# A change to a kernel

A Trainium2 kernel in raw Bass. Each change is traced through the code before it is run; then its result is given, and at the end why.

## The inputs

From the reference program:

~~~python
kernel_name = 'mk_decoder_preln_d2_seqx_r8_d6f03a'
~~~

The reference program's inputs, by name, type and shape:

~~~text
x: float32 [32, 56, 128]
ctx_1024: float32 [32, 1500, 128]
L0_attn_Wq: float32 [128, 128]
L0_attn_Wk: float32 [128, 128]
L0_attn_Wv: float32 [128, 128]
L0_attn_rel_table: float32 [255, 16]
L0_attn_gamma: float32 [128]
L0_attn_beta: float32 [128]
L0_xattn_Wq: float32 [128, 1024]
L0_xattn_bq: float32 [1024]
L0_xattn_Wk: float32 [128, 1024]
L0_xattn_bk: float32 [1024]
L0_xattn_Wv: float32 [128, 1024]
L0_xattn_bv: float32 [1024]
L0_xattn_Wo: float32 [1024, 128]
L0_xattn_bo: float32 [128]
L0_ffn_Wg: float32 [128, 8]
L0_ffn_W1: float32 [8, 128, 512]
L0_ffn_b1: float32 [8, 512]
L0_ffn_W2: float32 [8, 512, 128]
L0_ffn_b2: float32 [8, 128]
L1_attn_k1: float32 [16, 128]
L1_attn_k2: float32 [16, 128]
L1_attn_k3: float32 [16, 128]
L1_attn_a1: float32 [16, 64, 1]
L1_attn_a2: float32 [16, 64, 1]
L1_attn_b1: float32 [16, 64, 1]
L1_attn_b2: float32 [16, 64, 1]
L1_attn_c: float32 [16, 64, 1]
L1_attn_value_weight: float32 [16, 128, 64]
L1_attn_output_weight: float32 [16, 128, 64]
L1_xattn_Wq: float32 [128, 128]
L1_xattn_Wk: float32 [128, 128]
L1_xattn_Wv: float32 [128, 128]
L1_xattn_Wo: float32 [128, 128]
L1_ffn_shared_gate: float32 [256, 128]
L1_ffn_shared_up: float32 [256, 128]
L1_ffn_shared_down: float32 [128, 256]
L1_ffn_gate_w: float32 [8, 128, 256]
L1_ffn_up_w: float32 [8, 128, 256]
L1_ffn_down_w: float32 [8, 256, 128]
L1_ffn_router_w: float32 [8, 128]
L1_ffn_routing_bias: float32 [8]
~~~

## The kernel

This version passes the check below. Parts that the changes do not touch are left out, as marked.

~~~python
import numpy as np
import concourse.bass as bass
from contextlib import ExitStack
from concourse import mybir
ALU = mybir.AluOpType
ACT = mybir.ActivationFunctionType
F32 = mybir.dt.float32
BF16 = mybir.dt.bfloat16
F16 = mybir.dt.float16
AX = mybir.AxisListType.X
B, S, D, H = 32, 56, 128, 16
NT = 16
TP = NT * 128
SK = 1500
KT, NK = 125, 12
# ... lines 16 to 20 left out
    def wait_ge(self, sem, n):
        if self.had.get(id(sem), 0) < n:
            self.had[id(sem)] = n
            self.e.wait_ge(sem, n)
class Signal:
    def __init__(self, sem, base, step):
        self.sem, self.base, self.step = sem, base, step
# ... lines 28 to 33 left out
        if engine in self.parts:
            self.parts[engine](e, w)
def decoder(nc, a, out):
    with ExitStack() as ctx:
# ... lines 38 to 40 left out
        def signal(name, total, step=1):
            if name not in sems:
                sems[name] = [ctx.enter_context(nc.semaphore(name)), 0]
            s = Signal(sems[name][0], sems[name][1], step)
            sems[name][1] += total * step
            return s
        ps = ctx.enter_context(nc.psum_tensor("ps", [128, 8, 512], F32))
# ... lines 48 to 57 left out
        def mem(n, dt=F32):
            w = n if dt == F32 else (n + 1) // 2
            place["used"] += w
            assert place["used"] <= ARENA_WORDS, place["used"]
            o = place["used"] - w if place["low"] else ARENA_WORDS - place["used"]
            v = ARENA[:, o:o + w]
            return v if dt == F32 else v.bitcast(dt)
        ln_sum, ln_var, ln_eps = signal("ln_sum", 96), signal("ln_var", 96), signal("ln_eps", 96)
        ln_inv, ln_x, ln_t, ln_out = (signal("ln_" + n, 96) for n in ("inv", "x", "t", "out"))
# ... lines 67 to 114 left out
        free = [None] * 8
# ... lines 116 to 136 left out
        def l0_attn():
# ... lines 138 to 157 left out
            q_mm, k_mm, q_cp, k_cp = (signal(n, 4) for n in ("q_mm", "k_mm", "q_cp", "k_cp"))
            doubled, v_mm, v_cp = signal("doubled", 8), signal("v_mm", 8), signal("v_cp", 8)
            heads_p, heads_d, scored = signal("heads_p", 16), signal("heads_d", 16), signal("scored", 16)
            maxed, shifted, exped = signal("maxed", 16), signal("shifted", 16), signal("exped", 16)
# ... lines 162 to 165 left out
            ring, at = 0, {}
# ... lines 167 to 185 left out
            def pe(e, w):
# ... lines 187 to 209 left out
                for n in range(4):
                    bq, bk = 2 + 2 * (n % 2), 3 + 2 * (n % 2)
                    sl = slice(512 * n, 512 * n + 512)
# ... lines 213 to 349 left out
            def pool(e, w):
# ... lines 351 to 365 left out
                for t in range(NT + 4):
# ... lines 367 to 376 left out
                    if 0 <= v < NT:
                        w.wait_ge(*gb_in(2))
                        w.wait_ge(*post_y(v + 1))
                        e.tensor_tensor(y[:, v % 2, :], y[:, v % 2, :], gam, ALU.mult).then_inc(post_g.sem, 1)
                        w.wait_ge(*post_g(v + 1))
                        e.tensor_tensor(y[:, v % 2, :], y[:, v % 2, :], bet, ALU.add).then_inc(post_b.sem, 1)
                        w.wait_ge(*post_b(v + 1))
                        e.tensor_tensor(XR[:, v, :], XR[:, v, :], y[:, v % 2, :], ALU.add).then_inc(added.sem, 1)
# ... lines 385 to 387 left out
        def l0_xattn():
# ... lines 389 to 416 left out
            q_mm, k_mm, q_cp, k_cp = (signal(n, NT) for n in ("q_mm", "k_mm", "q_cp", "k_cp"))
            v_mm, v_cp = signal("v_mm", B), signal("v_cp", B)
            scored, maxed, shifted, exped = (signal(n, 16) for n in ("scored", "maxed", "shifted", "exped"))
# ... lines 420 to 429 left out
            def prep_dve(e, w):
                w.wait_ge(*xw_in(len(loads)))
                e.tensor_scalar(mskb, msk, 8.0, None, ALU.mult).then_inc(consts.sem, 1)
                w.wait_ge(*id_in(1))
                e.tensor_copy(idb, ident[:, :]).then_inc(consts.sem, 1)
            def pe(e, w):
# ... lines 436 to 443 left out
                def keys(t):
# ... lines 445 to 450 left out
                def values(t):
# ... lines 452 to 459 left out
                def scores(t):
# ... lines 461 to 465 left out
                    w.wait_ge(*k_cp(t + 1))
# ... lines 467 to 474 left out
                def turn(t):
# ... lines 476 to 532 left out
            def dve(e, w):
                def queries(t):
# ... lines 535 to 537 left out
                    e.tensor_tensor(qT[:, t % 2], ps[:, Q_BANK:Q_BANK + 2, :].rearrange("p g (c n) -> p (g c) n", c=4),
                                    bq.unsqueeze(2).broadcast_to([128, 8, 128]), ALU.add).then_inc(q_cp.sem, 1)
                def keys(t):
# ... lines 541 to 543 left out
                    e.tensor_tensor(kT[:, t % 2].rearrange("p (g c) b k -> p g c (b k)", g=2),
                                    ps[:, K_BANK:K_BANK + 2, 0:448].rearrange("p g (c n) -> p g c n", c=4),
                                    bk_.rearrange("p (g c) -> p g c", g=2).unsqueeze(3).broadcast_to([128, 2, 4, 112]),
                                    ALU.add).then_inc(k_cp.sem, 1)
# ... lines 548 to 551 left out
                for t in range(NT + 2):
                    i = t % 3
                    Ei = E[:, i, :, :, 0:56]
                    if t < NT:
# ... lines 556 to 562 left out
                        e.tensor_tensor(Ei, sv, mx[:, i].unsqueeze(3).broadcast_to([128, 8, 2, 56]),
                                        ALU.subtract).then_inc(shifted.sem, 1)
                    if t + 1 < NT:
                        queries(t + 1)
                    if t < NT:
                        w.wait_ge(*exped(t + 1))
                        e.tensor_reduce(sm[:, i], Ei, AX, ALU.add).then_inc(summed.sem, 1)
# ... lines 570 to 575 left out
                    if 1 <= t <= NT:
                        w.wait_ge(*added(t))
                        w.wait_ge(*projected(t))
                        e.tensor_tensor(XR[:, t - 1, :], ps[:, O_BANK, 0:128], XR[:, t - 1, :], ALU.add).then_inc(joined.sem, 1)
                        w.wait_ge(*joined(t))
                        ln_stats(e, w, 2, t - 1)
            def act(e, w):
                def values(t):
                    if t >= 2:
                        w.wait_ge(*applied(2 * t - 2))
                    for b in range(2):
                        w.wait_ge(*v_mm(2 * t + b + 1))
                        e.copy(V[0:120, t % 2, b, :], ps[0:120, V_BANK + b, :]).then_inc(v_cp.sem, 1)
                w.wait_ge(*xb_mm(1))
                e.copy(xb, ps[:, 0, 0:128]).then_inc(xb_cp.sem, 1)
                values(0)
                for t in range(NT + 2):
# ... lines 593 to 599 left out
                    if t < NT:
                        w.wait_ge(*shifted(t + 1))
                        e.activation(E[:, t % 3, :, :, 0:56], E[:, t % 3, :, :, 0:56], ACT.Exp, bias=0.0, scale=0.125) \
                            .then_inc(exped.sem, 1)
# ... lines 604 to 614 left out
            def pool(e, w):
                w.wait_ge(*xb_cp(1))
                for t in range(NT):
                    e.tensor_tensor(XR[:, t, :], XR[:, t, :], xb, ALU.add).then_inc(added.sem, 1)
                for t in range(NT + 1):
                    if t < NT:
# ... lines 621 to 623 left out
                        e.tensor_tensor(Ei, Ei, rc[:, i].rearrange("p c r -> p (c r)").unsqueeze(2).broadcast_to([128, 16, 56]),
                                        ALU.mult).then_inc(divided.sem, 1)
# ... lines 626 to 629 left out
        def top2(e, w, L, M, t1, t8, L2, rev, best, key):
# ... lines 631 to 633 left out
            for k in range(2):
# ... lines 635 to 638 left out
                e.tensor_tensor(t8, t8, r8, ALU.mult).then_inc(best.sem, 1)
# ... lines 640 to 645 left out
                if k == 0:
                    e.tensor_scalar(t8, M[0], -3e38, None, ALU.mult).then_inc(best.sem, 1)
                    w.wait_ge(*best(c + 1))
                    e.tensor_tensor(L2, t8, L, ALU.add).then_inc(best.sem, 1)
# ... lines 650 to 653 left out
        def experts(xT, ne, nchunk, up, down, hT, W, bias, gate, sg, weighted, chore, hidden_zero):
# ... lines 655 to 719 left out
            def dve(e, w):
                for k in range(len(jobs) + 1):
                    if k < len(jobs) and gate:
# ... lines 723 to 725 left out
                        for c in range(nchunk):
# ... lines 727 to 732 left out
                            e.tensor_tensor(hv, o2, g, ALU.mult).then_inc(hidden.sem, 1)
# ... lines 734 to 738 left out
                    for t in range(4):
# ... lines 740 to 743 left out
                        if weighted(x):
                            e.scalar_tensor_tensor(XR[:, tile, :], o, W[:, tile, x:x + 1], XR[:, tile, :],
                                                   ALU.mult, ALU.add).then_inc(summed.sem, 1)
                        else:
                            e.tensor_tensor(XR[:, tile, :], o, XR[:, tile, :], ALU.add).then_inc(summed.sem, 1)
# ... lines 749 to 759 left out
        def l0_ffn():
# ... lines 761 to 763 left out
            b1 = mem(32).rearrange("p (e c) -> p e c", e=8)
# ... lines 765 to 788 left out
            x_pe, x_dve, x_act, x_pool, _ = experts(
# ... lines 790 to 843 left out
            def dve(e, w):
# ... lines 845 to 850 left out
                e.tensor_tensor(G, L, b8(t2), ALU.subtract).then_inc(gates.sem, 1)
                w.wait_ge(*gate_exp(1))
                e.tensor_reduce(t2, G, AX, ALU.add).then_inc(gates.sem, 1)
# ... lines 854 to 856 left out
                e.tensor_tensor(G, G, b8(t2), ALU.mult).then_inc(gates.sem, 1)
                top2(e, w, L, (M1, M2), t1, t8, L2, rev, best, 0)
                for k in range(2):
                    e.tensor_scalar(Mb[k], (M1, M2)[k], val, None, ALU.mult).then_inc(picked.sem, 1)
                for k in range(2):
# ... lines 862 to 865 left out
                    e.tensor_tensor((K1, K2)[k], (K1, K2)[k], (M1, M2)[k], ALU.mult).then_inc(kept.sem, 1)
                w.wait_ge(*kept(4))
                e.tensor_tensor(K1, K1, K2, ALU.add).then_inc(kept.sem, 1)
                e.tensor_tensor(t8, M1, M2, ALU.add).then_inc(weigh.sem, 1)
                w.wait_ge(*weigh(1))
                e.tensor_tensor(t8, t8, G, ALU.mult).then_inc(weigh.sem, 1)
                w.wait_ge(*weigh(2))
                e.tensor_reduce(t3, t8, AX, ALU.add).then_inc(weigh.sem, 1)
                w.wait_ge(*weigh(3))
                e.tensor_scalar(t3, t3, 1e-9, None, ALU.add).then_inc(weigh.sem, 1)
# ... lines 876 to 878 left out
                e.tensor_tensor(W, G, b8(t3), ALU.mult).then_inc(weigh.sem, 1)
                w.wait_ge(*weigh(6))
                e.tensor_tensor(W, W, K1, ALU.mult).then_inc(weighed.sem, 1)
                for n in range(4):
                    w.wait_ge(*b2_mm(n + 1))
                    e.tensor_tensor(XR[:, 4 * n:4 * n + 4, :], ps[:, 5 + n % 2, :].rearrange("p (t n) -> p t n", t=4),
                                    XR[:, 4 * n:4 * n + 4, :], ALU.add).then_inc(b2_add.sem, 1)
                w.wait_ge(*b2_add(4))
                x_dve(e, w)
            def act(e, w):
                w.wait_ge(*gates(2))
                e.activation(G, G, ACT.Exp, bias=0.0, scale=1.0).then_inc(gate_exp.sem, 1)
                for n in range(4):
                    w.wait_ge(*w_turn(n + 1))
                    e.copy(wT[0:8, 512 * n:512 * n + 512], ps[0:8, 3 + n % 2, :]).then_inc(w_cp.sem, 1)
# ... lines 894 to 899 left out
        def l1_attn():
# ... lines 901 to 939 left out
            def chore_dve(e, w, i):
# ... lines 941 to 944 left out
                if part == 0:
                    w.wait_ge(*a1_in(len(loads)))
                    w.wait_ge(*a2_in(3 + 2 * r))
                    e.scalar_tensor_tensor(ar, A_, nv, ar, ALU.mult, ALU.add).then_inc(angle.sem, 1)
                    w.wait_ge(*angle(5 * r + 1))
                    e.tensor_scalar(ai, ar, 1.0 / TWO_PI, 12582912.0, ALU.mult, ALU.add).then_inc(angle.sem, 1)
                    w.wait_ge(*angle(5 * r + 2))
                    e.tensor_scalar(ai, ai, 12582912.0, None, ALU.subtract).then_inc(angle.sem, 1)
                elif part == 1:
                    w.wait_ge(*angle(5 * r + 3))
                    e.scalar_tensor_tensor(ar, ai, -6.28125, ar, ALU.mult, ALU.add).then_inc(angle.sem, 1)
                    w.wait_ge(*angle(5 * r + 4))
                    e.scalar_tensor_tensor(ar, ai, -(TWO_PI - 6.28125), ar, ALU.mult, ALU.add).then_inc(angle.sem, 1)
                    w.wait_ge(*angle(5 * r + 5))
                    e.tensor_scalar(ar, ar, 3.1415925, -3.1415925, ALU.min, ALU.max).then_inc(p2_clip.sem, 1)
                else:
                    w.wait_ge(*sine(r + 1))
                    e.tensor_tensor(ar, ar, C_, ALU.mult).then_inc(total.sem, 1)
                    w.wait_ge(*total(2 * r + 1))
                    e.tensor_reduce(Pk, h16(ar), AX, ALU.add).then_inc(total.sem, 1)
# ... lines 965 to 970 left out
            def pe(e, w):
# ... lines 972 to 994 left out
                def turn(t):
# ... lines 996 to 1024 left out
            def dve(e, w):
                w.wait_ge(*total(4))
                e.tensor_scalar(P2, P2, 20.0, -20.0, ALU.min, ALU.max).then_inc(p2_clip.sem, 1)
                for t in range(NT + 4):
                    if t < NT:
# ... lines 1030 to 1033 left out
                        e.tensor_tensor(zi[:, 0:16], ps[:, Z_BANK, 0:16], P1, ALU.add).then_inc(z_step.sem, 1)
# ... lines 1035 to 1039 left out
                    if t < NT:
# ... lines 1041 to 1044 left out
                        e.tensor_tensor(h16(U[:, t % 2]), h16(Vs[:, t % 3]), wide(zi[:, 0:16]), ALU.mult).then_inc(u_mul.sem, 1)
                    u = t - 1
                    if 0 <= u < NT:
# ... lines 1048 to 1051 left out
                        e.tensor_tensor(zi[:, 32:48], zi[:, 32:48], P2, ALU.mult).then_inc(d_step.sem, 1)
                        w.wait_ge(*d_step(6 * u + 1))
                        w.wait_ge(*runz_mm(u + 1))
                        e.tensor_tensor(den, ps[:, Z_BANK, 64:80], zi[:, 32:48], ALU.mult).then_inc(d_step.sem, 1)
                        w.wait_ge(*d_step(6 * u + 2))
                        e.tensor_tensor(den, den, zi[:, 16:32], ALU.add).then_inc(d_step.sem, 1)
# ... lines 1058 to 1060 left out
                        e.tensor_tensor(zi[:, 16:32], zi[:, 16:32], den, ALU.mult).then_inc(d_step.sem, 1)
                        e.tensor_tensor(zi[:, 32:48], zi[:, 32:48], den, ALU.mult).then_inc(d_step.sem, 1)
# ... lines 1063 to 1066 left out
                        e.tensor_tensor(h16(O[:, u % 2]), ps[:, 3:5, :].rearrange("p b (h k) -> p (b h) k", h=8),
                                        wide(zi[:, 32:48]), ALU.mult).then_inc(o_mul.sem, 1)
                    u = t - 3
                    if 0 <= u < NT:
                        w.wait_ge(*projected(u + 1))
                        e.tensor_tensor(XR[:, u, :], ps[:, X_BANK, 0:128], XR[:, u, :], ALU.add).then_inc(joined.sem, 1)
                        w.wait_ge(*joined(u + 1))
                        ln_stats(e, w, 4, u)
            def act(e, w):
                w.wait_ge(*p2_clip(3))
                e.activation(P2, P2, ACT.Exp, bias=0.0, scale=1.0).then_inc(p2_exp.sem, 1)
                for t in range(NT + 4):
                    if t < NT:
                        zi = z[:, t % 3, :]
                        w.wait_ge(*z_step(3 * t + 3))
                        e.activation(zi, zi, ACT.Exp, bias=0.0, scale=1.0).then_inc(z_exp.sem, 1)
# ... lines 1083 to 1085 left out
                        e.copy(Vs[:, t % 3].rearrange("p (b n) -> p b n", b=2), ps[:, 0:2, :]).then_inc(v_cp.sem, 1)
# ... lines 1087 to 1096 left out
            def pool(e, w):
                for t in range(NT + 3):
                    u = t - 1
                    if 0 <= u < NT:
# ... lines 1101 to 1104 left out
                        e.tensor_tensor(h16(O2), h16(Vs[:, u % 3]), wide(z[:, u % 3, 16:32]), ALU.mult).then_inc(o2_mul.sem, 1)
                        w.wait_ge(*o_mul(u + 1))
                        w.wait_ge(*o2_mul(u + 1))
                        e.tensor_tensor(O[:, u % 2], O[:, u % 2], O2, ALU.add).then_inc(o_add.sem, 1)
# ... lines 1109 to 1111 left out
            return Stage(load=load, chore_dve=chore_dve, chore_act=chore_act, pe=pe, dve=dve, act=act, pool=pool,
                         end=lambda: [ln_t(80), ln_x(80), ln_out(80), ln_inv(80)])
        def l1_xattn():
            wq, wqr, wk, wv, wo = (mem(128) for _ in range(5))
            hm = mem(2)
            cos, sin = mem(SK), mem(SK)
            cq, sq = mem(64), mem(64)
# ... lines 1119 to 1126 stand in the diff
            Qh, Ql = mem(TP, BF16), mem(TP, BF16)
            QS = mem(4 * TP, BF16).rearrange("p (g n) -> p g n", g=4)
            Q0 = mem(2 * 448, BF16).rearrange("p (i g j s) -> p i g j s", i=2, g=4, j=2)
            Q1 = mem(2 * 448, BF16).rearrange("p (i n) -> p i n", i=2)
            NP_ = 4
            Pb = mem(NP_ * 896).rearrange("p (i n) -> p i n", i=NP_)
# ... lines 1133 to 1135 left out
            MS = mem(4 * 128).rearrange("p (g n) -> p g n", g=4)
# ... lines 1137 to 1142 left out
            loads = [(wq, a[p + "WqT"]), (wqr, a[p + "WqRT"]), (wk, a[p + "WkT"]), (wv, a[p + "WvT"]), (wo, a[p + "WoT"]), (hm, a["c_own"]), (cos, a["c_cos"]),
                     (sin, a["c_sin"]), (cq, a["c_cosq"]), (sq, a["c_sinq"])]
            loads += [(KS[r:r + 16].rearrange("p i g k -> p (i g k)"), a["c_ones"]) for r in (48, 112)]
            c1_in, qs_in = signal("c1_in", len(loads), 16), signal("qs_in", 6, 16)
            ctx_in = [signal("ctx_in%d" % i, (B + 2 - i) // 3, 16) for i in range(3)]
            ks_in = [signal("ks_in%d" % i, 6 * (B // 4), 16) for i in range(4)]
            ctx_of = lambda b: ctx_in[b % 3](b // 3 + 1)
            ks_of = lambda b: ks_in[b % 4](6 * (b // 4) + 6)
            kd_in = [signal("kd_in%d" % i, B, 16) for i in range(2)]
            kd_of = lambda b: kd_in[b % 2](2 * (b // 2) + 2)
            qd_in = signal("qd_in", 2, 16)
            KD = nc.dram_tensor("key_parts", [2, 2, 128, SK], BF16, kind="Internal").ap()
            QD = nc.dram_tensor("query_parts", [2, 128, TP], BF16, kind="Internal").ap()
# ... lines 1156 to 1164 stand in the diff
            shift_step, shift_t, q_full = signal("shift_step", 4 * B), signal("shift_t", B), signal("q_full", B)
            scored, exped = signal("scored", 2 * NK * B), signal("exped", 2 * NK * B)
            applied, owned = signal("applied", NK * B), signal("owned", B)
            o_mm, o_rc, o_div, o_t, o_cp = (signal("o_" + n, B) for n in ("mm", "rc", "div", "t", "cp"))
            projected, joined = signal("projected", NT), signal("joined", NT)
            def side(b):
                f = [[] for _ in range(NK)]
# ... lines 1172 to 1178 stand in the diff
                    for q in range(3):
                        f[6 + 2 * q].append(("values", b + 2, q))
                if b + 1 < B:
                    f[8].append(("full", b + 1))
# ... lines 1183 to 1195 stand in the diff
                    for ch in range(3):
                        yield ("keys", b, ch)
                    for ch in range(3):
                        yield from (("blend", b, ch), ("split", b, ch))
# ... lines 1200 to 1202 left out
                    if b < 2:
                        for q in range(3):
                            yield ("values", b, q)
                    if b == 1:
                        for k in range(12):
                            yield ("peak", 0, k)
# ... lines 1209 to 1212 left out
                for n in range(B * NK + 2):
                    b, kt = divmod(n, NK)
                    if n < B * NK:
                        yield ("score", b, kt)
                        if kt < 6 and b + 1 < B:
                            yield ("peak", b + 1, 6 + kt)
                        if kt >= 6 and b + 2 < B:
                            yield ("peak", b + 2, kt - 6)
                    if n >= 3 and n % 2:
                        yield ("apply", *divmod(n - 3, NK))
                        yield ("apply", *divmod(n - 2, NK))
                        if kt == 1:
                            yield ("own", b - 1)
# ... lines 1226 to 1241 stand in the diff
            def load(e, w):
                for dst, src in loads:
                    e.dma_start(dst, src).then_inc(c1_in.sem, 16)
                for b in range(3):
# ... lines 1246 to 1255 left out
            def sp(e, w):
                for k, src in enumerate((Qh, Ql)):
                    w.wait_ge(*q_split(k + 1))
                    e.dma_start(QD[k], src).then_inc(qd_in.sem, 16)
# ... lines 1260 to 1274 stand in the diff
                        for k, (src, made) in enumerate(((Kh, k_hi), (Kl, k_lo))):
                            w.wait_ge(*made(3 * b + 3))
                            e.dma_start(KD[b % 2, k], src).then_inc(kd_in[b % 2].sem, 16)
                        if b >= 4:
# ... lines 1279 to 1281 left out
                    elif step[0] == "values" and step[2] == 2 and step[1] + 3 < B:
# ... lines 1283 to 1286 left out
            def pe(e, w):
                w.wait_ge(*c1_in(len(loads)))
                for n in range(4):
                    sl = slice(512 * n, 512 * n + 512)
# ... lines 1291 to 1294 left out
                    e.matmul(ps[:, 1, :], wqr, xT[:, sl], start=True, stop=True).then_inc(q_mm.sem, 1)
                    free[0] = free[1] = q_step(3 * n + 2)
                for step in order():
                    kind, b = step[:2]
                    b1 = at.get(step)
                    if kind == "keys":
                        ch = step[2]
                        w.wait_ge(*ctx_of(b))
                        w.wait_ge(*free[b1])
# ... lines 1304 to 1306 left out
                    elif kind == "values":
                        q = step[2]
                        w.wait_ge(*ctx_of(b))
                        w.wait_ge(*free[b1])
                        for k in range(4):
                            kt = 4 * q + k
# ... lines 1313 to 1316 left out
                    elif kind == "peak":
                        g, ch = divmod(step[2], 3)
                        w.wait_ge(*ks_of(b))
                        w.wait_ge(*masked(b + 1))
                        for h in range(2):
                            w.wait_ge(*free[b1 + h])
# ... lines 1323 to 1327 left out
                        free[b1] = free[b1 + 1] = peaked(12 * b + step[2] + 1)
                    elif kind == "full":
                        w.wait_ge(*shift_step(4 * b + 4))
                        w.wait_ge(*free[b1])
                        for g in range(4):
                            m = e.transpose(ps[:, b1, 112 * g:112 * g + 112], MS[0:112, g, :], ident[0:112, 0:112])
                        m.then_inc(shift_t.sem, 1)
                        free[b1] = q_full(b + 1)
                    elif kind == "score":
                        kt = step[2]
                        n = NK * b + kt
# ... lines 1339 to 1352 stand in the diff
                                    m.then_inc(scored.sem, 1)
                    elif kind == "apply":
                        kt = step[2]
                        n = NK * b + kt
                        w.wait_ge(*blank(5))
                        w.wait_ge(*v_cp(3 * b + kt // 4 + 1))
                        w.wait_ge(*exped(2 * n + 2))
                        if kt == 0 and b:
                            w.wait_ge(*owned(b))
                        for x in range(8):
                            c, u = x % 4, x // 4
                            m = e.matmul(ps[32 * c:32 * c + 17, 3, 112 * u:112 * u + 112], V[0:KT, b % 3, kt, x, :],
# ... lines 1365 to 1368 left out
                    elif kind == "fold":
                        w.wait_ge(*owned(b + 1))
                        w.wait_ge(*free[b1])
# ... lines 1372 to 1375 left out
                    elif kind == "turn":
                        w.wait_ge(*free[b1])
                        w.wait_ge(*o_div(b + 1))
                        e.transpose(ps[:, b1, 0:56], Y[0:56, :], ident[0:56, 0:56]).then_inc(o_t.sem, 1)
                        free[b1] = o_cp(b + 1)
                    elif kind == "out":
                        t = step[1]
                        w.wait_ge(*free[b1])
                        w.wait_ge(*o_cp(2 * t + 2))
                        e.matmul(ps[:, b1, 0:128], YT[:, t % 2, :], wo, start=True, stop=True).then_inc(projected.sem, 1)
# ... lines 1386 to 1389 left out
            def dve(e, w):
# ... lines 1391 to 1398 left out
                for n in range(4):
                    sl = slice(512 * n, 512 * n + 512)
                    w.wait_ge(*q_mm(n + 1))
                    e.tensor_tensor(v8(Q[:, sl]), v8(ps[:, 0, :]), bc(cq), ALU.mult).then_inc(q_step.sem, 1)
                    if n:
                        w.wait_ge(*q_step(3 * n))
                    e.tensor_tensor(v8(Qt), v8(ps[:, 1, :]), bc(sq), ALU.mult).then_inc(q_step.sem, 1)
                    w.wait_ge(*q_step(3 * n + 2))
                    e.tensor_tensor(Q[:, sl], Q[:, sl], Qt, ALU.add).then_inc(q_step.sem, 1)
# ... lines 1408 to 1410 left out
                e.tensor_tensor(Ql, Q[:, :], Qh, ALU.subtract).then_inc(q_split.sem, 1)
                for step in order():
                    kind, b = step[:2]
                    b1 = at.get(step)
# ... lines 1415 to 1423 stand in the diff
                            w.wait_ge(*shift_step(4 * (b - 2) + 1))
                        w.wait_ge(*peak_mm(12 * b + step[2] + 1))
                        e.tensor_reduce(mxp[0:112, b % 2, 2 * g:2 * g + 2, ch], ps[0:112, b1:b1 + 2, 0:500], AX, ALU.max) \
                            .then_inc(peaked.sem, 1)
                    elif kind == "shift":
# ... lines 1429 to 1435 left out
                        hi, lo = (MS[0:112].rearrange("p g (t r) -> p g t r", t=2)[:, :, :, 48 + k] for k in range(2))
                        gt = lambda v: v[0:112, :].rearrange("p (g t) -> p g t", g=4)
                        e.tensor_copy(hi, gt(mxh)).then_inc(shift_step.sem, 1)
                        e.tensor_tensor(lo, gt(mx8), gt(mxh), ALU.subtract).then_inc(shift_step.sem, 1)
                    elif kind == "full":
                        if b >= 2:
                            w.wait_ge(*scored(2 * NK * (b - 1)))
                        w.wait_ge(*masked(b + 1))
                        w.wait_ge(*shift_t(b + 1))
                        e.tensor_tensor(Q1[:, b % 2, :], ps[:, b1, 0:448], Q0[:, b % 2].rearrange("p g j s -> p (g j s)"),
                                        ALU.add).then_inc(q_full.sem, 1)
# ... lines 1447 to 1458 left out
                    elif kind == "out":
                        t = step[1]
                        w.wait_ge(*projected(t + 1))
                        e.tensor_tensor(XR[:, t, :], ps[:, b1, 0:128], XR[:, t, :], ALU.add).then_inc(joined.sem, 1)
                    elif kind == "norm":
# ... lines 1464 to 1466 left out
            def act(e, w):
                w.wait_ge(*blank(5))
                for step in order():
                    kind, b = step[:2]
# ... lines 1471 to 1480 stand in the diff
                            w.wait_ge(*applied(NK * (b - 3) + 4 * q + 4))
                        w.wait_ge(*v_mm(3 * b + q + 1))
                        e.copy(V[0:KT, b % 3, 4 * q:4 * q + 4, :, 0:16],
                               ps[0:KT, b1, :].rearrange("p (k g n) -> p k g n", k=4, g=8)).then_inc(v_cp.sem, 1)
                    elif kind == "score":
                        kt = step[2]
                        n = NK * b + kt
                        if n >= NP_:
# ... lines 1489 to 1495 stand in the diff
                            w.wait_ge(*o_mm(b))
                        w.wait_ge(*applied(NK * b + NK))
                        e.copy(Om, ps[:, 3, 0:224]).then_inc(owned.sem, 1)
                    elif kind == "turn":
# ... lines 1500 to 1502 left out
                        w.wait_ge(*o_t(b + 1))
                        e.copy(YT[:, t % 2, 64 * (b % 2):64 * (b % 2) + 56], ps[:, b1, 0:56]).then_inc(o_cp.sem, 1)
                    elif kind == "finish":
                        w.wait_ge(*q_split(2))
# ... lines 1507 to 1533 stand in the diff
                        w.wait_ge(*qs_in(6))
                        if b >= 2:
# ... lines 1536 to 1543 stand in the diff
            wr, rb = mem(8), mem(8)
            wg = mem(9 * 256).rearrange("p (e f) -> p e f", e=9)
            wu = mem(9 * 256).rearrange("p (e f) -> p e f", e=9)
            wd = mem(9 * 256).rearrange("p (e c n) -> p e c n", e=9, c=2)
# ... lines 1548 to 1565 left out
            x_pe, x_dve, x_act, _, x_end = experts(
# ... lines 1567 to 1580 left out
            def dve(e, w):
                w.wait_ge(*f1_in(len(loads)))
                w.wait_ge(*routed(1))
                e.tensor_tensor(L, ps[:, 0, 0:128].rearrange("p (t e) -> p t e", t=NT),
                                rb.unsqueeze(1).broadcast_to([128, NT, 8]), ALU.add).then_inc(logits.sem, 1)
                w.wait_ge(*logit_exp(1))
                e.tensor_scalar(L, L, 1.0, None, ALU.add).then_inc(logits.sem, 1)
# ... lines 1588 to 1591 left out
                e.tensor_tensor(t8, M1, M2, ALU.add).then_inc(weigh.sem, 1)
                w.wait_ge(*weigh(1))
                e.tensor_tensor(W, L, t8, ALU.mult).then_inc(weigh.sem, 1)
                w.wait_ge(*weigh(2))
                e.tensor_reduce(t1, W, AX, ALU.add).then_inc(weigh.sem, 1)
# ... lines 1597 to 1599 left out
                e.tensor_tensor(W, W, t1.unsqueeze(2).broadcast_to([128, NT, 8]), ALU.mult).then_inc(weighed.sem, 1)
                w.wait_ge(*weighed(1))
                x_dve(e, w)
            def act(e, w):
                w.wait_ge(*logits(1))
                e.activation(L, L, ACT.Exp, bias=0.0, scale=-1.0).then_inc(logit_exp.sem, 1)
# ... lines 1606 to 1614 left out
        def program(engine, e, w):
            for k, s in enumerate(stages):
                if k:
                    for mark in stages[k - 1].parts["end"]():
                        w.wait_ge(*mark)
# ... lines 1620 to 1624 left out
        def on_sync(e):
# ... lines 1626 to 1629 left out
            for mark in stages[5].parts["end"]():
                w.wait_ge(*mark)
# ... lines 1632 to 1658 left out
def constants():
# ... lines 1660 to 1667 left out
    c["c_valid"] = valid.astype(np.float32)[:, None]
    c["c_causal"] = np.tile(np.where(np.arange(56)[None, :] <= q[:, None], 0.0, -1e10), (1, 8)).astype(np.float32)
    same = (p[:, None] // 64 == p[None, :] // 64) & valid[:, None] & valid[None, :]
    c["c_tri"] = (same & (p[:, None] <= p[None, :])).astype(np.float32)
    c["c_tristrict"] = (valid[:, None] & (p[:, None] < p[None, :])).astype(np.float32)
    c["c_rev"] = np.tile(8.0 - np.arange(8), (128, 1)).astype(np.float32)
    c["c_n"] = np.where(valid, np.linspace(0.0, 1.0, 56, dtype=np.float32)[np.minimum(q, 55)], 0)[:, None].astype(np.float32)
    inv = (1.0 / np.float32(10000.0) ** (np.arange(0, 8, 2, dtype=np.float32) / 8)).astype(np.float32)
    fr = np.outer(np.arange(SK, dtype=np.float32), inv).astype(np.float32)
    emb = np.concatenate([fr, fr], -1)
    cos, sin = np.cos(emb).T, np.sin(emb).T
# ... lines 1679 to 1685 stand in the diff
    c["c_ones"] = np.ones((16, 16 * SK), mybir.dt.np(BF16))
    return c
def kernel(**inputs):
    import numpy as _np
# ... lines 1690 to 1733 left out
~~~

## The check

Each version is built for the chip and then run in the instruction-level simulator with its race detector on. The run must end, and the outputs must be finite and agree with the reference within bounds. A version can fail by a data race, a semaphore race, a deadlock, NaN or inf, wrong values, a read of memory that it has not written, or a refusal by the build. The simulator fills memory that was never written with NaN and refuses most reads of bytes that still belong to an earlier tile.

## Change 1, to the kernel above

~~~diff
--- before.py
+++ after.py
@@ -1119,8 +1119,8 @@
             C = mem(3 * SK).rearrange("p (i k) -> p i k", i=3)
             KS = mem(4 * 4 * SK, BF16).rearrange("p (i g k) -> p i g k", i=4, g=4)
             V = mem(3 * NK * 136).rearrange("p (i t g n) -> p i t g n", i=3, t=NK, g=8)
-            NT_ = 4
-            T1, T2 = (mem(NT_ * 500).rearrange("p (i k) -> p i k", i=NT_) for _ in range(2))
+            T0, T1 = (mem(n * 500).rearrange("p (i k) -> p i k", i=n) for n in (2, 3))
+            T2 = mem(500)
             Kh, Kl = mem(SK, BF16), mem(SK, BF16)
             Q = XT[1]
             Qt = mem(512)
@@ -1156,9 +1156,8 @@
             blank = signal("blank", 5)
             q_mm, q_step, q_split = signal("q_mm", 4), signal("q_step", 12), signal("q_split", 2)
             k_mm = signal("k_mm", 3 * B)
-            sw_in = [signal("sw_in%d" % i, 2 * ((3 * B + NT_ - 1 - i) // NT_), 16) for i in range(NT_)]
-            sw_of = lambda n: sw_in[n % NT_](2 * (n // NT_) + 2)
-            k_cp, k_cos, k_sin, k_sum, k_hi, k_lo = (signal("k_" + n, 3 * B) for n in ("cp", "cos", "sin", "sum", "hi", "lo"))
+            k_cp, k_cos, k_sum, k_hi, k_lo = (signal("k_" + n, 3 * B) for n in ("cp", "cos", "sum", "hi", "lo"))
+            k_sin = signal("k_sin", 6 * B)
             masked = signal("masked", B)
             v_mm, v_cp = signal("v_mm", 3 * B), signal("v_cp", 3 * B)
             peak_mm, peaked = signal("peak_mm", 12 * B), signal("peaked", 12 * B)
@@ -1172,7 +1171,7 @@
                 if b + 3 < B:
                     for ch in range(3):
                         f[2 * ch].append(("keys", b + 3, ch))
-                        f[2 * ch + 3] += [("blend", b + 3, ch), ("split", b + 3, ch)]
+                        f[2 * ch + 1] += [("blend", b + 3, ch), ("split", b + 3, ch)]
                 if b + 1 < B:
                     f[6].append(("shift", b + 1))
                 if b + 2 < B:
@@ -1183,13 +1182,11 @@
                 if b + 3 < B:
                     f[10].append(("mask", b + 3))
                 if b >= 1:
-                    f[4].append(("fold", b - 1))
-                    f[6].append(("turn", b - 1))
-                    if b % 2 == 0:
-                        f[10].append(("out", b // 2 - 1))
-                        f[11].append(("norm", b // 2 - 1))
-                    elif b >= 3:
-                        f[2].append(("finish", b // 2 - 1))
+                    f[6].append(("fold", b - 1))
+                    f[10].append(("turn", b - 1))
+                if b >= 3 and b % 2:
+                    for kt, step in ((1, "out"), (3, "norm"), (5, "finish")):
+                        f[kt].append((step, (b - 3) // 2))
                 return f
             def order():
                 for b in range(3):
@@ -1226,16 +1223,17 @@
                     if n < B * NK:
                         yield from side(b)[kt]
                 yield from (("fold", B - 1), ("turn", B - 1), ("out", NT - 1), ("norm", NT - 1), ("finish", NT - 1))
-            at, turn, before = {}, 0, None
+            at, ring, pair = {}, 0, 0
             for step in order():
-                if before in ("keys", "values", "full") and step[0] in ("out", "full", "fold", "turn", "finish"):
-                    at[step] = 5 + 2 * (1 - turn)
-                elif step[0] in ("keys", "values", "peak", "full", "fold", "turn", "out", "finish"):
-                    at[step] = 4 + 2 * turn
-                    turn = 1 - turn
-                else:
-                    continue
-                before = step[0]
+                if step[0] == "peak":
+                    at[step] = 4 + 2 * (pair % 2)
+                    pair += 1
+                elif step[0] == "score":
+                    at[step] = ring % 3, (ring + 1) % 3
+                    ring += 2
+                elif step[0] in ("keys", "values", "full", "fold", "turn", "out", "finish"):
+                    at[step] = ring % 3
+                    ring += 1
             finishes = lambda t: ([t - 1] if t else []) + ([t] if t == NT - 1 else [])
             def fetch(e, w, b):
                 e.dma_start(C[:, b % 3, :], a["ctxT"][b]).then_inc(ctx_in[b % 3].sem, 16)
@@ -1260,15 +1258,7 @@
                 w.wait_ge(*qd_in(2))
                 stack(e, QS, QD, (0, 1, 0), qs_in)
                 for step in order():
-                    if step[0] == "keys":
-                        n = 3 * step[1] + step[2]
-                        x = n % NT_
-                        if n >= NT_:
-                            w.wait_ge(*k_sum(n - NT_ + 1))
-                        w.wait_ge(*k_cp(n + 1))
-                        for r in (0, 64):
-                            e.dma_start(T2[r:r + 64, x, :], T1[64 - r:128 - r, x, :]).then_inc(sw_in[x].sem, 16)
-                    elif step[0] == "split" and step[2] == 2:
+                    if step[0] == "split" and step[2] == 2:
                         b = step[1]
                         if b >= 2:
                             w.wait_ge(*ks_of(b - 2))
@@ -1339,14 +1329,13 @@
                         w.wait_ge(*ks_of(b))
                         w.wait_ge(*q_full(b + 1))
                         for h in range(2):
-                            u = (2 * n + h) % 3
-                            if free[u]:
-                                w.wait_ge(*free[u])
-                            free[u] = exped(2 * n + h + 1)
+                            if free[b1[h]]:
+                                w.wait_ge(*free[b1[h]])
+                            free[b1[h]] = exped(2 * n + h + 1)
                         for g in range(4):
                             for h in range(2):
                                 r = slice(64 * h, 64 * h + 64)
-                                m = e.matmul(ps[0:KT, (2 * n + h) % 3, 112 * g:112 * g + 112],
+                                m = e.matmul(ps[0:KT, b1[h], 112 * g:112 * g + 112],
                                              KS[r, b % 4, g, KT * kt:KT * kt + KT], Q1[r, b % 2, 112 * g:112 * g + 112],
                                              start=True, stop=True)
                                 if g == 3:
@@ -1415,9 +1404,11 @@
                     if kind == "blend":
                         ch = step[2]
                         n = 3 * b + ch
-                        T = T1[:, n % NT_, :]
-                        w.wait_ge(*sw_of(n))
-                        e.tensor_tensor(T, T, cos[:, 500 * ch:500 * ch + 500], ALU.mult).then_inc(k_cos.sem, 1)
+                        if n >= 3:
+                            w.wait_ge(*k_lo(n - 2))
+                        w.wait_ge(*k_cp(n + 1))
+                        e.tensor_tensor(T1[:, n % 3, :], T0[:, n % 2, :], cos[:, 500 * ch:500 * ch + 500], ALU.mult) \
+                            .then_inc(k_cos.sem, 1)
                     elif kind == "peak":
                         g, ch = divmod(step[2], 3)
                         if b >= 2:
@@ -1471,10 +1462,11 @@
                     b1 = at.get(step)
                     if kind == "keys":
                         n = 3 * b + step[2]
-                        if n >= NT_:
-                            w.wait_ge(*k_lo(n - NT_ + 1))
+                        if n >= 2:
+                            w.wait_ge(*k_cos(n - 1))
+                            w.wait_ge(*k_sin(2 * n - 2))
                         w.wait_ge(*k_mm(n + 1))
-                        e.copy(T1[:, n % NT_, :], ps[:, b1, 0:500]).then_inc(k_cp.sem, 1)
+                        e.copy(T0[:, n % 2, :], ps[:, b1, 0:500]).then_inc(k_cp.sem, 1)
                     elif kind == "values":
                         q = step[2]
                         if b >= 3:
@@ -1489,7 +1481,7 @@
                             w.wait_ge(*applied(n - NP_ + 1))
                         for h in range(2):
                             w.wait_ge(*scored(2 * n + h + 1))
-                            e.activation(Pb[0:KT, n % NP_, 448 * h:448 * h + 448], ps[0:KT, (2 * n + h) % 3, 0:448], ACT.Exp,
+                            e.activation(Pb[0:KT, n % NP_, 448 * h:448 * h + 448], ps[0:KT, b1[h], 0:448], ACT.Exp,
                                          bias=0.0, scale=1.0).then_inc(exped.sem, 1)
                     elif kind == "own":
                         if b:
@@ -1507,27 +1499,37 @@
                         for t in finishes(step[1]):
                             ln_copy(e, w, 5, t, b1)
             def pool(e, w):
+                between = []
                 for step in order():
                     kind, b = step[:2]
                     if kind == "blend":
                         ch = step[2]
                         n = 3 * b + ch
-                        x = n % NT_
+                        sl = slice(500 * ch, 500 * ch + 500)
                         w.wait_ge(*c1_in(len(loads)))
-                        w.wait_ge(*sw_of(n))
-                        e.tensor_tensor(T2[:, x, :], T2[:, x, :], sin[:, 500 * ch:500 * ch + 500], ALU.mult).then_inc(k_sin.sem, 1)
+                        w.wait_ge(*k_cp(n + 1))
+                        if n:
+                            w.wait_ge(*k_sum(n))
+                        for mark in between:
+                            w.wait_ge(*mark)
+                        between = []
+                        for u in range(2):
+                            r = 64 * u
+                            e.tensor_tensor(T2[r:r + 64, :], T0[64 - r:128 - r, n % 2, :], sin[64 - r:128 - r, sl], ALU.mult) \
+                                .then_inc(k_sin.sem, 1)
+                            w.wait_ge(*k_sin(2 * n + u + 1))
                         w.wait_ge(*k_cos(n + 1))
-                        w.wait_ge(*k_sin(n + 1))
-                        e.tensor_tensor(T1[:, x, :], T1[:, x, :], T2[:, x, :], ALU.add).then_inc(k_sum.sem, 1)
+                        e.tensor_tensor(T1[:, n % 3, :], T1[:, n % 3, :], T2, ALU.add).then_inc(k_sum.sem, 1)
                     elif kind == "split":
                         ch = step[2]
                         sl = slice(500 * ch, 500 * ch + 500)
                         if b:
                             w.wait_ge(*kd_of(b - 1))
                         w.wait_ge(*k_sum(3 * b + ch + 1))
-                        e.tensor_copy(Kh[:, sl], T1[:, (3 * b + ch) % NT_, :]).then_inc(k_hi.sem, 1)
+                        e.tensor_copy(Kh[:, sl], T1[:, (3 * b + ch) % 3, :]).then_inc(k_hi.sem, 1)
                         w.wait_ge(*k_hi(3 * b + ch + 1))
-                        e.tensor_tensor(Kl[:, sl], T1[:, (3 * b + ch) % NT_, :], Kh[:, sl], ALU.subtract).then_inc(k_lo.sem, 1)
+                        e.tensor_tensor(Kl[:, sl], T1[:, (3 * b + ch) % 3, :], Kh[:, sl], ALU.subtract).then_inc(k_lo.sem, 1)
+                        between.append(k_lo(3 * b + ch + 1))
                     elif kind == "mask":
                         w.wait_ge(*c1_in(len(loads)))
                         w.wait_ge(*blank(5))
@@ -1536,8 +1538,10 @@
                             w.wait_ge(*q_full(b - 1))
                         e.tensor_tensor(Q0[:, b % 2], QS[:, :, 64 * b:64 * b + 56].unsqueeze(2).broadcast_to([128, 4, 2, 56]),
                                         hm.unsqueeze(1).unsqueeze(3).broadcast_to([128, 4, 2, 56]), ALU.mult).then_inc(masked.sem, 1)
+                        between.append(masked(b + 1))
                     elif kind == "norm":
                         ln_power(e, w, 5, step[1])
+                        between.append(ln_inv(80 + step[1] + 1))
             return Stage(load=load, chore_pool=chore_pool, sp=sp, pe=pe, dve=dve, act=act, pool=pool,
                          end=lambda: [ln_t(96), ln_x(96), ln_out(96), ln_inv(96), joined(NT)])
         def l1_ffn():
@@ -1679,7 +1683,7 @@
     dim = 4 * (p // 64) + p // 8 % 4
     sgn = np.where(p < 64, -1.0, 1.0)[:, None]
     c["c_cos"] = cos[dim].astype(np.float32)
-    c["c_sin"] = (sin[dim] * sgn).astype(np.float32)
+    c["c_sin"] = (sin[dim] * -sgn).astype(np.float32)
     sc = 1.0 / np.sqrt(8)
     c["c_cosq"] = np.ascontiguousarray(cos[dim, :64] * sc).astype(np.float32)
     c["c_sinq"] = np.ascontiguousarray(sin[dim, :64] * sgn * sc).astype(np.float32)
~~~

### Trace

**Step 1. Inventory, hunk by hunk.**
- Buffers: T1, T2 of 4 slots x 500 words each become T0 (2 slots), T1 (3 slots), T2 (1 slot).
- Signals: `sw_in`/`sw_of` go; `k_sin` grows from 3B to 6B.
- `side`: blend/split move from kt 2ch+3 to 2ch+1; fold moves to kt 6, turn to 10; out/norm/finish move to kt 1/3/5 of odd b >= 3, t=(b-3)//2.
- `at`: peaks alternate between pairs 4-5 and 6-7; score takes two slots of a ring of banks 0..2, and keys, values, full, fold, turn, out, finish take one.
- `sp`: the half-swap DMAs go.
- PE and ACT scores use `b1[h]`.
- DVE blend reads T0 and writes T1; ACT keys writes T0.
- Pool blend: two 64-partition multiplies across halves, then an add; a `between` list of marks is waited.
- `c_sin` gets the opposite sign.

**Step 2. Space and counts.** T buffers go from 4000 to 3000 words, so this stage's use of the arena shrinks. Per n, `k_sin` gets two increments; 3B x 2 = 6B, matching the declaration. `sw_in` has no printed user left after the diff.

**Step 3. T0 reuse, two slots.** Keys n writes `T0[:, n % 2, :]` after `k_cos(n - 1)` and `k_sin(2 * n - 2)`. For n=2, slot 0 was read by DVE blend 0 (k_cos 1) and Pool blend 0 (k_sin 1 and 2). The waits are k_cos>=1 and k_sin>=2. For n=50 they are k_cos>=49 and k_sin>=98, which is the end of blend 48. Both readers of the slot are covered. Both blends wait `k_cp(n + 1)`, so the write precedes the reads.

**Step 4. T1 reuse, three slots.** Blend n writes slot n%3, last read by split n-3, whose `k_lo` is the (n-2)th: `w.wait_ge(*k_lo(n - 2))`. The `k_hi` read of that slot was itself waited before the `k_lo` instruction. The Pool add waits `k_cos(n + 1)`, and split waits `k_sum(3 * b + ch + 1)`. Every access to T1 has its semaphore.

**Step 5. T2, one slot, on Pool.** Does Pool program order have to carry anything across Q7 cores? The Trainium skill's GPSIMD page says that consecutive Pool instructions are no barrier between cores. Multiply u=0 writes T2[0:64] from T0[64:128]; u=1 writes T2[64:128] from T0[0:64]. After each comes `w.wait_ge(*k_sin(2 * n + u + 1))`, so both halves have landed before the add. The next n overwrites T2 only after `k_sum(n)`, the add of n-1. `between` additionally drains k_lo, masked and ln_inv. Ordered by semaphores throughout.

**Step 6. Operand legality.** Both inputs of each multiply start at 64-r, the same partition, and cover 64 rows; the output starts at r. All three are SBUF, and every shape is [64,500]. The quadrant rule concerns two inputs starting differently, and on VectorE. The Trainium skill does not say that a GpSimd output must start where its inputs do. Nothing printed shows a refusal; some doubt remains here.

**Step 7. Signs and values.** Old: row p got swapped value times sin[dim(p)]*sgn(p). New: row p reads row p±64 of both, with sin[dim(p±64)]*(-sgn(p±64)). Since -sgn(p±64) = sgn(p), the sign agrees. The dims of the halves differ by 4, but `emb = np.concatenate([fr, fr], -1)` makes those columns equal. `c_sinq` keeps its own sign. The product is the same.

**Step 8. The prologue, as a deadlock question.** For b=0, keys 0,1,2 precede all blends in order, yet ACT's keys 2 waits for blend 0. DVE has no keys step, so its blend 0 needs only k_cp(1). Pool blend 0 needs c1_in, k_cp(1) and k_cos(1). Both can finish while ACT waits. For b=1, keys 5 waits for blend 3; DVE blend 3 needs k_lo(1) and k_cp(4), both reachable. For b=2, keys 8 waits for blend 6, with the b=0 peaks ahead on DVE; those need PE, ks_of(0) and masked(1), not a later ACT step in the printed lines. Lines 1200-1202 and 1209-1212 are left out. No cycle appears.

**Step 9. Steady state.** Keys(b+3,ch) at kt 2ch waits on blend n-2, at least one kt back or in the previous b. Pool blend waits on earlier steps plus the same step's k_cp and k_cos. Score n on ACT needs applied(n-3): for n even, the applies at n-1 reached n-3; for n odd, those at n-2 reached n-4. PE's bank waits point at consumers of earlier steps. ACT, DVE, Pool and SP use the same order, so the waits point backwards.

**Step 10. The ring of banks.** Keys (0,0..2) take banks 0,1,2. Score takes e.g. (1,2); a following keys takes 0. Score waits `free[b1[h]]` and replaces it with `exped(2 * n + h + 1)`; full sets q_full, turn sets o_cp. ACT reads `ps[0:KT, b1[h], 0:448]`, the same tuple. Banks 0 and 1 start with `q_step(3 * n + 2)`, at the last trip q_step(11), after both bank reads. A finish with no t (finish 0) takes a slot without work, leaving the older valid mark. The setting lines for keys, values, fold, out and finish are left out, but they take `b1` in the printed parts. Peaks take whole pairs 4-5, 6-7 with `free[b1 + h]`; bank 3 stays with apply. No bank has two users.

**Step 11. Is free[2] set?** Keys (0,2) does `w.wait_ge(*free[b1])` unguarded, while score guards with `if free[...]`. If free[2] were None, the unpacking would raise while building. `free = [None] * 8` belongs to the decoder and outlives stages. The unguarded starts at banks 4 to 7 in the passing version show marks carried in from earlier stages, and l0_attn has `bq, bk = 2 + 2 * (n % 2), ...`, which uses bank 2. The line that sets free[2] is left out; this is a residual risk.

**Step 12. Fold, turn, out, norm, finish.** own(b-1) comes at kt 1, fold at 6, turn at 10. out(t) at b=2t+3, kt 1, needs turn(2t+1), which is at b=2t+2, kt 10: earlier. b=3 gives t=0 and b=31 gives t=14; the tail gives 15 after turn(31), so each t occurs once. YT slot t%2 is next written by turn(2t+4) at b=2t+5, after out(t). Norm follows out, and finish follows norm, as before. `ln_inv(80 + step[1] + 1)` reaches 96, the base of stage 5 plus 16.

**Step 13. The SP queue.** The swap DMAs leave together with their k_sum and k_cp waits; those guarded only T1 and T2. Split still waits `made(3 * b + 3)`, and Pool still waits `kd_of(b - 1)` before rewriting Kh. The earlier split at kt 5 waits, on the printed lines, only for earlier steps and for its own `k_hi` and `k_lo`.

**Step 14. Weighing.** No fault was followed to its end. The riskiest new access is the cross-half Pool multiply into the single T2, closed by `w.wait_ge(*k_sin(2 * n + u + 1))` and `w.wait_ge(*k_sum(n))`. Remaining doubts are free[2] and the shifted Pool output, either of which would be a build refusal. A pass is the forecast.

Verdict before the run: it passes the check (chance of passing: 79 in 100).

### Result

The version passed the check. It also gave the right result on a Trainium2 chip.

## Why change 1 passed

A near version failed with a data race:

~~~text
RaceCondition: Serialization hazard (Pool instruction with Q7 core 4 reading SBUF partitions 64-79 then Pool instruction with Q7 core 0 reading SBUF partitions 64-79): the earlier instruction is Pool instruction #271 and engine Pool is only synchronized with Pool instructions through #270 when the current instruction issues; two Q7 cores both reading, or both writing, the same 16 SBUF partitions at the same time can corrupt data and hang the Pool engine (seen on trn2 hardware). Make the Pool engine wait for the earlier instruction's completion before it issues the current one.
Earlier instruction:
[cut]
~~~

From that version to this one (the hunks that bear on the fault; 4 others are left out):

~~~diff
--- before.py
+++ after.py
@@ -1157,5 +1157,6 @@
             q_mm, q_step, q_split = signal("q_mm", 4), signal("q_step", 12), signal("q_split", 2)
             k_mm = signal("k_mm", 3 * B)
-            k_cp, k_cos, k_sin, k_sum, k_hi, k_lo = (signal("k_" + n, 3 * B) for n in ("cp", "cos", "sin", "sum", "hi", "lo"))
+            k_cp, k_cos, k_sum, k_hi, k_lo = (signal("k_" + n, 3 * B) for n in ("cp", "cos", "sum", "hi", "lo"))
+            k_sin = signal("k_sin", 6 * B)
             masked = signal("masked", B)
             v_mm, v_cp = signal("v_mm", 3 * B), signal("v_cp", 3 * B)
@@ -1466,5 +1465,5 @@
                         if n >= 2:
                             w.wait_ge(*k_cos(n - 1))
-                            w.wait_ge(*k_sin(n - 1))
+                            w.wait_ge(*k_sin(2 * n - 2))
                         w.wait_ge(*k_mm(n + 1))
                         e.copy(T0[:, n % 2, :], ps[:, b1, 0:500]).then_inc(k_cp.sem, 1)
@@ -1501,4 +1500,5 @@
                             ln_copy(e, w, 5, t, b1)
             def pool(e, w):
+                between = []
                 for step in order():
                     kind, b = step[:2]
@@ -1511,9 +1511,13 @@
                         if n:
                             w.wait_ge(*k_sum(n))
-                        for r in (0, 64):
-                            m = e.tensor_tensor(T2[r:r + 64, :], T0[64 - r:128 - r, n % 2, :], sin[64 - r:128 - r, sl], ALU.mult)
-                        m.then_inc(k_sin.sem, 1)
+                        for mark in between:
+                            w.wait_ge(*mark)
+                        between = []
+                        for u in range(2):
+                            r = 64 * u
+                            e.tensor_tensor(T2[r:r + 64, :], T0[64 - r:128 - r, n % 2, :], sin[64 - r:128 - r, sl], ALU.mult) \
+                                .then_inc(k_sin.sem, 1)
+                            w.wait_ge(*k_sin(2 * n + u + 1))
                         w.wait_ge(*k_cos(n + 1))
-                        w.wait_ge(*k_sin(n + 1))
                         e.tensor_tensor(T1[:, n % 3, :], T1[:, n % 3, :], T2, ALU.add).then_inc(k_sum.sem, 1)
                     elif kind == "split":
@@ -1526,4 +1530,5 @@
                         w.wait_ge(*k_hi(3 * b + ch + 1))
                         e.tensor_tensor(Kl[:, sl], T1[:, (3 * b + ch) % 3, :], Kh[:, sl], ALU.subtract).then_inc(k_lo.sem, 1)
+                        between.append(k_lo(3 * b + ch + 1))
                     elif kind == "mask":
                         w.wait_ge(*c1_in(len(loads)))
@@ -1534,6 +1539,8 @@
                         e.tensor_tensor(Q0[:, b % 2], QS[:, :, 64 * b:64 * b + 56].unsqueeze(2).broadcast_to([128, 4, 2, 56]),
                                         hm.unsqueeze(1).unsqueeze(3).broadcast_to([128, 4, 2, 56]), ALU.mult).then_inc(masked.sem, 1)
+                        between.append(masked(b + 1))
                     elif kind == "norm":
                         ln_power(e, w, 5, step[1])
+                        between.append(ln_inv(80 + step[1] + 1))
             return Stage(load=load, chore_pool=chore_pool, sp=sp, pe=pe, dve=dve, act=act, pool=pool,
                          end=lambda: [ln_t(96), ln_x(96), ln_out(96), ln_inv(96), joined(NT)])
~~~

The weakest place is the first cross-half multiply on Pool. `T0[64 - r:128 - r, n % 2, :]` with r = 0 starts at partition 64, so core 0 reads partitions 64-79. A full-height Pool operation starting at 0 reads those with core 4. Q7 cores are counted from the operand's start partition (settled fact), and the message gives the rule: two cores must not both read, or both write, the same 16 partitions while the earlier instruction is unfinished.

The near version already waited `k_sum(n)`, but not all of the Pool work issued after that add. Its message names #271, with Pool synchronized only through #270. It does not name the code line; the earlier instruction is likely the `Kl` subtract of a split, since `k_hi` is waited before it and `k_lo` was not. Mask and norm could follow the add in the same way.

In this version `between` collects `k_lo`, `masked` and `ln_inv`, and `for mark in between: w.wait_ge(*mark)` drains them before the multiply. Each multiply now increments `k_sin` and is waited, so the full-height add meets neither unfinished. The kernel before the change swapped halves by DMA, and its printed `blend` and `split` operations on Pool all ran from partition 0.

The trace in hindsight. Step 5 decided it: it cites the missing barrier between cores and sees every mark waited, but argues only that data has landed. It never maps core 0 against core 4 on partitions 64-79, and treats `between` as an extra.

Step 14 is false in "closed by `w.wait_ge(*k_sin(2 * n + u + 1))` and `w.wait_ge(*k_sum(n))`": the near version had `k_sum(n)` and still raced, so the `between` waits are also needed. Its absent per-multiply wait was not tested alone.

The counts recompute: `k_sin` 98 at n = 50, 4000 to 3000 words, t = 14 at b = 31.

Steps 8, 10 and 11 leaned on left-out lines. The pass settles the doubts about `free[2]` and the shifted Pool output of step 6.

To carry over. When a Pool instruction's operands start at another partition than those of neighbouring Pool work, map cores to partitions from each operand's start, and check that every unfinished Pool instruction before it, reads included, is waited for, not only the producer of its data.
